# A change to a kernel

A Trainium2 kernel in Tile for eight cores. Each change is traced through the code before it is run; then its result is given, and at the end why.

## The inputs

From the reference program:

~~~python
kernel_name = 'mk_xattn_ffn_d1_seqx_r4_6c2756'
~~~

The reference program's inputs, by name, type and shape, before any split over the cores:

~~~text
x: bfloat16 [8, 256, 256]
ctx_1024: bfloat16 [8, 256, 256]
L0_xattn_wq: bfloat16 [256, 256]
L0_xattn_bq: bfloat16 [256]
L0_xattn_wk: bfloat16 [256, 256]
L0_xattn_bk: bfloat16 [256]
L0_xattn_wv: bfloat16 [256, 256]
L0_xattn_bv: bfloat16 [256]
L0_ffn_wqkv: bfloat16 [2, 256, 1536]
L0_ffn_q_scale: bfloat16 [2, 64]
L0_ffn_k_scale: bfloat16 [2, 64]
L0_ffn_wo: bfloat16 [2, 512, 256]
L0_ffn_ln_g: bfloat16 [2, 256]
L0_ffn_ln_b: bfloat16 [2, 256]
L0_ffn_w1: bfloat16 [2, 256, 1364]
L0_ffn_b1: bfloat16 [2, 1364]
L0_ffn_w2: bfloat16 [2, 682, 256]
L0_ffn_b2: bfloat16 [2, 256]
~~~

## The kernel

This version passes the check below.

~~~python
import numpy as np
import ml_dtypes
import concourse.bass as bass
import concourse.tile as tile
from concourse import mybir
BF = mybir.dt.bfloat16
F32 = mybir.dt.float32
ALU = mybir.AluOpType
ACTF = mybir.ActivationFunctionType
AX = mybir.AxisListType
NEG = -1e30
HID = 682
def input_shard_spec():
    core = ("core_a", "core_b", "hbm")
    return {"x": (core, None, None), "ctx_1024": (core, None, None)}
def _consts():
    bf = ml_dtypes.bfloat16
    p = np.arange(128)
    parts = {}
    parts["ident"] = np.eye(128)
    pm = np.zeros((128, 2))
    pm[:, 0] = (p // 16) % 2 == 0
    pm[:, 1] = (p // 16) % 2 == 1
    parts["pmask"] = pm
    sel32 = np.zeros((128, 16))
    for g in range(4):
        for h in range(16):
            sel32[32 * g + h, h] = -1.0
    sel64 = np.zeros((128, 8))
    for g in range(2):
        for h in range(8):
            sel64[64 * g + h, h] = -1.0
    parts["sel32"] = sel32
    parts["sel64"] = sel64
    parts["m_up"] = np.where(p[None, :] >= p[:, None], 0.0, NEG)
    parts["m_lo"] = np.where(p[None, :] <= p[:, None], 0.0, NEG)
    half = np.arange(0, 64, 2, dtype=np.float64)
    inv = 1.0 / 10000.0 ** (half / 64)
    t = np.arange(256, dtype=np.float64)
    fr = t[:, None] * inv[None, :]
    fr = np.concatenate([fr, fr], -1)
    base = (half + 0.4 * 64) / (1.4 * 64)
    power = (t - 128) / 64.0
    sc = base[None, :] ** power[:, None]
    sc = np.concatenate([sc, sc], -1)
    sgn = np.where(np.arange(64) < 32, 1.0, -1.0)[None, :]
    cos, sin = np.cos(fr), np.sin(fr) * sgn
    tabs = np.stack([cos * sc * 8.0, sin * sc * 8.0, cos / sc, sin / sc], 1)
    parts["tabs"] = tabs.reshape(2, 128, 256).transpose(1, 0, 2).reshape(128, 512)
    offs, o = {}, 0
    for k, v in parts.items():
        offs[k] = (o, o + v.shape[1])
        o += v.shape[1]
    packed = np.concatenate(list(parts.values()), axis=1).astype(bf)
    return packed, offs
SCHED = (
    (
        "000000a000b00011111100000000000011111101010101010101010101010101010101010101010101010101010101010101"
        "0101010101010101010101010101010101010101010101010101010101010101010101010101010101010101010101010101"
        "010101010101010101010101010101010101010101010101010101010"
    ),
    (
        "1111111111111111f"
    ),
    (
        "11111"
    ),
)
def kernel(tc, ins, outs):
    nc = tc.nc
    out = outs[0]
    packed, offs = _consts()
    d_packed = nc.inline_tensor(packed, name="c_packed")
    with (
        tc.tile_pool(name="const", bufs=1) as cp,
        tc.tile_pool(name="work", bufs=1) as wp,
        tc.tile_pool(name="stat", bufs=4) as sp,
        tc.tile_pool(name="small", bufs=1, space=bass.MemoryType.PSUM) as ps,
    ):
        def small(t, slot, shape, dt=F32):
            return ps.tile(shape, dt, tag=f"s{slot}{t}", name=f"s{slot}{t}")
        def order(later, earlier):
            tc.add_manual_dep(later.ins, earlier.ins.name, mybir.DependencyInfo(mybir.DependencyClass.NoSync, mybir.DependencyReason.DATA), reason="order")
        state = {"last": None, "set": None}
        def act(o, i, f, any_set=False, **kw):
            if any_set:
                return nc.scalar.activation(o, i, f, **kw)
            want = "gelu_and_others" if f == ACTF.Gelu else "natural_log_exp_and_others"
            if state["set"] != want:
                ld = nc.scalar.preload_act_table_set(want)
                for prev in state["last"] or ():
                    order(ld, prev)
                state["set"], state["ld"], state["last"] = want, ld, []
            ins_ = nc.scalar.activation(o, i, f, **kw)
            order(ins_, state["ld"])
            state["last"].append(ins_)
            return ins_
        x_sb = cp.tile([128, 2, 256], BF, name="x_sb")
        ctx_sb = cp.tile([128, 2, 256], BF, name="ctx_sb")
        ncol = packed.shape[1]
        cpk = cp.tile([128, ncol], BF, name="cpk")
        K = {k: cpk[:, a:b] for k, (a, b) in offs.items()}
        ident = K["ident"]
        def one(r, n=128):
            return ident[:, r:r + 1].broadcast_to([128, n])
        wq = cp.tile([128, 2, 256], BF, name="wq")
        wk = cp.tile([128, 2, 256], BF, name="wk")
        wv = cp.tile([128, 2, 256], BF, name="wv")
        srow = cp.tile([128, 128], BF, name="srow")
        bk_r = cp.tile([128, 256], BF, name="bk_r")
        bq_r = cp.tile([128, 256], BF, name="bq_r")
        bv_r = cp.tile([128, 256], BF, name="bv_r")
        vrow = cp.tile([128, 128], BF, name="vrow")
        b1row = cp.tile([128, 2, 1536], BF, name="b1row")
        onec = cp.tile([128, 1], BF, name="onec")
        nc.vector.memset(onec[:], 1.0)
        junk = cp.tile([128, 512], BF, name="junk")
        nc.vector.memset(junk[:], 0.0)
        nc.vector.memset(bk_r[:], 0.0)
        nc.gpsimd.memset(bv_r[:], 0.0)
        nc.gpsimd.memset(bq_r[:], 0.0)
        lnb = cp.tile([128, 1], F32, name="lnb")
        nc.vector.memset(lnb[:], 16.0 * float(np.log(2.0)))
        eps = cp.tile([128, 1], F32, name="eps")
        nc.vector.memset(eps[:], 1e-5)
        mhalf = cp.tile([128, 16], F32, name="mhalf")
        nc.vector.memset(mhalf[:], -0.5)
        nc.vector.memset(srow[:], 0.0)
        nc.vector.memset(vrow[:], 0.0)
        nc.vector.memset(b1row[:], 0.0)
        nc.vector.memset(b1row[0:1, :, HID:HID + 1], 0.125)
        nc.vector.memset(b1row[0:1, :, 768 + HID:768 + HID + 1], 8.0)
        def wload(e, t, src):
            e.dma_start(out=t, in_=src.rearrange("(k p) n -> p k n", p=128))
        c0 = offs["pmask"][1]
        nc.sync.dma_start(out=x_sb[:], in_=ins["x"][0].rearrange("(t p) d -> p t d", p=128))
        nc.scalar.dma_start(out=ctx_sb[:], in_=ins["ctx_1024"][0].rearrange("(t p) d -> p t d", p=128))
        nc.sync.dma_start(out=cpk[:, 0:c0], in_=d_packed[:, 0:c0])
        wload(nc.scalar, wk[:], ins["L0_xattn_wk"][:, :])
        nc.sync.dma_start(out=bk_r[0:1, :], in_=ins["L0_xattn_bk"][:].unsqueeze(0))
        wload(nc.scalar, wv[:], ins["L0_xattn_wv"][:, :])
        nc.sync.dma_start(out=bv_r[0:1, :], in_=ins["L0_xattn_bv"][:].unsqueeze(0))
        wload(nc.sync, wq[:], ins["L0_xattn_wq"][:, :])
        nc.sync.dma_start(out=bq_r[0:1, :], in_=ins["L0_xattn_bq"][:].unsqueeze(0))
        W = []
        for l in range(2):
            w = {}
            w["qkv"] = cp.tile([128, 2, 1536], BF, name=f"wqkv{l}")
            w["wo"] = cp.tile([128, 4, 256], BF, name=f"wo{l}")
            w["w1"] = cp.tile([128, 2, 1536], BF, name=f"w1{l}")
            w["w2"] = cp.tile([128, 6, 256], BF, name=f"w2{l}")
            nc.gpsimd.memset(w["w1"][:, :, HID:768], 0.0)
            nc.gpsimd.memset(w["w1"][:, :, 768 + HID:1536], 0.0)
            nc.gpsimd.memset(w["w2"][:, 5, :], 0.0)
            W.append(w)
        for l in range(2):
            w = W[l]
            if l == 0:
                nc.sync.dma_start(out=srow[0:1, :], in_=ins["L0_ffn_q_scale"][:, :].flatten().unsqueeze(0))
                nc.sync.dma_start(out=srow[1:2, :], in_=ins["L0_ffn_k_scale"][:, :].flatten().unsqueeze(0))
                nc.sync.dma_start(out=cpk[:, c0:ncol], in_=d_packed[:, c0:ncol])
                nc.sync.dma_start(out=vrow[0:4, :], in_=ins["L0_ffn_ln_g"][:, :].rearrange("l (c p) -> (l c) p", p=128))
                nc.sync.dma_start(out=vrow[4:8, :], in_=ins["L0_ffn_ln_b"][:, :].rearrange("l (c p) -> (l c) p", p=128))
                for j in range(2):
                    nc.sync.dma_start(out=b1row[0:1, :, 768 * j:768 * j + HID], in_=ins["L0_ffn_b1"][:, HID * j:HID * j + HID].unsqueeze(0))
            wload(nc.sync, w["qkv"][:], ins["L0_ffn_wqkv"][l])
            wload(nc.sync, w["wo"][:], ins["L0_ffn_wo"][l])
            for j in range(2):
                wload(nc.sync, w["w1"][:, :, 768 * j:768 * j + HID], ins["L0_ffn_w1"][l][:, HID * j:HID * j + HID])
            wload(nc.sync, w["w2"][:, 0:5, :], ins["L0_ffn_w2"][l][0:640])
            nc.sync.dma_start(out=w["w2"][0:42, 5, :], in_=ins["L0_ffn_w2"][l][640:682])
            nc.sync.dma_start(out=w["w2"][42:43, 5, :], in_=ins["L0_ffn_b2"][l:l + 1, :])
        def ln_apply(dst, src, mu, rs):
            nc.vector.tensor_scalar(dst, src, mu, rs, op0=ALU.subtract, op1=ALU.mult)
        mm = nc.tensor.matmul
        def warm(dst, src, n):
            for _ in range(n):
                mm(dst, src[:, 0:128], src, start=True, stop=True)
        recs = cp.tile([128, 64], F32, name="recs")
        ctxT = wp.tile([128, 2, 256], BF, name="ctxT")
        xnT = wp.tile([128, 2, 256], BF, name="xnT")
        xn = wp.tile([128, 2, 256], BF, name="xn")
        pmf = wp.tile([128, 2], F32, name="pmf")
        kT = wp.tile([128, 2, 2, 256], BF, name="kT")
        qT = wp.tile([128, 2, 256], BF, name="qT")
        vA = wp.tile([128, 2, 16, 17], BF, name="vA")
        nc.gpsimd.memset(vA[:, :, :, 16:17], 1.0)
        vec = wp.tile([128, 8], F32, name="vec")
        def prep_vec():
            pvec = small(1, "A", [128, 128], BF)
            nc.tensor.transpose(pvec[:], vrow[:], ident)
            nc.vector.tensor_copy(vec[:], pvec[:, 0:8])
        E = mybir.EngineType
        x1 = wp.tile([128, 2, 256], F32, name="x1")
        XTs = [wp.tile([128, 2, 258], BF, name=f"XT{l}") for l in range(2)]
        ys = [wp.tile([128, 256], BF, name=f"y{t}") for t in range(2)]
        L = []
        for l in range(2):
            d = {}
            d["oT"] = wp.tile([128, 4, 258], BF, name=f"oT{l}")
            nc.gpsimd.memset(d["oT"][:, :, 0:1], 0.0)
            nc.gpsimd.memset(XTs[l][:, :, 0:1], 0.0)
            d["vB"] = wp.tile([128, 2, 8, 65], BF, name=f"vB{l}")
            nc.gpsimd.memset(d["vB"][:, :, :, 64:65], 1.0)
            d["tb"] = wp.tile([128, 2, 2, 2, 64], BF, name=f"tb{l}")
            d["hat"] = [None, None]
            L.append(d)
        ld = nc.scalar.preload_act_table_set("natural_log_exp_and_others")
        state["set"], state["ld"], state["last"] = "natural_log_exp_and_others", ld, []
        def prep_tab():
            pq_ = small(0, "A", [128, 2, 2, 64])
            for j in range(2):
                mm(pq_[:, j], one(j), srow[:], start=True, stop=True)
            tv = K["tabs"].rearrange("p (t j a d) -> p t j a d", t=2, j=2, a=2)
            for l in range(2):
                for j in range(2):
                    nc.vector.tensor_tensor(L[l]["tb"][:, :, j], tv[:, :, j], pq_[:, j, l, None, None, :].broadcast_to([128, 2, 2, 64]), op=ALU.mult)
        def chain(t, exact=False):
            a, b = 128 * t, 128 * t + 128
            def stat(shape, name, dt=F32):
                return sp.tile(shape, dt, name=f"{name}_{t}")
            def ln(src, dst):
                st, ag, rs = stat([128, 6], "st"), stat([128, 2], "ag"), stat([128, 1], "rs")
                nc.vector.bn_stats(st[:], src)
                yield
                nc.vector.bn_aggr(ag[:], st[:])
                yield
                nc.vector.tensor_scalar(ag[:, 1:2], ag[:, 1:2], 1e-5, None, op0=ALU.add)
                yield
                nc.gpsimd.tensor_tensor(rs[:], ag[:, 1:2], mhalf[:, 0:1], op=ALU.pow)
                yield
                ln_apply(dst, src, ag[:, 0:1], rs[:])
                yield
            if exact:
                mx = stat([128, 16], "mx")
                mxb = stat([128, 4, 32], "mxb", BF)
                nc.vector.memset(mxb[:], 0.0)
                for c in range(2):
                    for gp in range(2):
                        b0 = 8 * c + 4 * gp
                        for par in range(2):
                            u = small(t, "CD"[par], [128, 2, 256])
                            for gi in range(2):
                                g = 2 * gp + gi
                                sl = slice(32 * g, 32 * g + 32)
                                mm(u[:, gi, :], qT[sl, c, a:b], kT[sl, par, c, :], start=True, stop=True)
                            nc.vector.tensor_reduce(mx[:, b0:b0 + 4].rearrange("p (a b) -> p b a", b=2)[:, par], u[:], axis=AX.X, op=ALU.max)
                nc.vector.tensor_copy(mxb[:, :, 0:16], mx[:, None, :].broadcast_to([128, 4, 16]))
                pm = small(t, "A", [128, 128], BF)
                nc.tensor.transpose(pm[:], mxb[:].rearrange("p a b -> p (a b)"), ident)
                mT = wp.tile([128, 128], BF, name=f"mT{t}")
                nc.vector.tensor_copy(mT[:], pm[:])
            P = wp.tile([128, 2, 2, 2, 2, 2, 128], BF, name=f"P{t}")
            for gp in range(2):
                for kt in range(2):
                    u = [small(kt, z, [128, 2, 2, 128]) for z in "CD"]
                    for c in range(2):
                        for par in range(2):
                            for gi in range(2):
                                g = 2 * gp + gi
                                sl = slice(32 * g, 32 * g + 32)
                                mm(u[gi][:, c, par, :], kT[sl, par, c, 128 * kt:128 * kt + 128], qT[sl, c, a:b], start=True, stop=not exact)
                                if exact:
                                    h = 8 * c + 2 * g + par
                                    mm(u[gi][:, c, par, :], K["sel32"][sl, h:h + 1].broadcast_to([32, 128]), mT[sl, :], start=False, stop=True)
                    yield
                    for gi in range(2):
                        act(P[:, kt, gp, gi], u[gi][:], ACTF.Exp, scale=0.25)
                        yield
            po = small(t, "A", [128, 16, 32])
            for gg in range(2):
                for c in range(2):
                    for h in range(8 * c + 4 * gg, 8 * c + 4 * gg + 4):
                        g, par = (h % 8) // 2, h % 2
                        for kt in range(2):
                            mm(po[:, h, 0:17], P[:, kt, g // 2, g % 2, c, par, :], vA[:, kt, h, :], start=(kt == 0), stop=(kt == 1))
                yield
            rec = recs[:, 16 * t:16 * t + 16]
            nc.vector.reciprocal(rec, po[:, :, 16])
            yield
            tmp = stat([128, 16, 16], "tmp")
            nc.vector.tensor_tensor(tmp[:], po[:, :, 0:16], rec[:, :, None].broadcast_to([128, 16, 16]), op=ALU.mult)
            yield
            nc.vector.tensor_tensor(x1[:, t, :], tmp[:].rearrange("p h d -> p (h d)"), x_sb[:, t, :], op=ALU.add)
            yield
            Xb = stat([128, 256], "Xb", BF)
            yield from ln(x1[:, t, :], Xb[:])
            pt = small(t, "B", [128, 2, 128], BF)
            for c in range(2):
                nc.tensor.transpose(pt[:, c, :], Xb[:, 128 * c:128 * c + 128], ident)
            yield
            nc.vector.tensor_copy(XTs[0][:, :, 1 + a:1 + b], pt[:])
            yield
            for l in range(2):
                w, d, XT = W[l], L[l], XTs[l]
                oT, vB, tb = d["oT"], d["vB"], d["tb"]
                hs = (XT[:, 0, 1 + a:1 + b], XT[:, 1, a:b])
                u = [small(t, "B", [128, 512]), small(t, "A", [128, 512])]
                pvv = small(t, "C", [128, 512])
                raw = wp.tile([128, 2, 8, 64], BF, name=f"raw{l}{t}")
                sq = wp.tile([128, 16, 64], BF, name=f"sq{l}{t}")
                fl = "p h d -> p (h d)"
                for dst, j in ((u[1], 1), (u[0], 0), (pvv, 2)):
                    for k in range(2):
                        mm(dst[:], hs[k], w["qkv"][:, k, 512 * j:512 * j + 512], start=(k == 0), stop=(k == 1))
                    yield
                    if j == 1:
                        nc.scalar.copy(raw[:, 1].rearrange(fl), u[1][:])
                        yield
                        nc.vector.tensor_tensor(sq[:, 8:16], raw[:, 1], raw[:, 1], op=ALU.mult)
                        yield
                    elif j == 0:
                        nc.scalar.copy(raw[:, 0].rearrange(fl), u[0][:])
                        yield
                        nc.vector.tensor_tensor(sq[:, 0:8], raw[:, 0], raw[:, 0], op=ALU.mult)
                        yield
                nc.scalar.copy(vB[:, t, :, 0:64], pvv[:].rearrange("p (h d) -> p h d", d=64))
                yield
                uA = wp.tile([128, 2, 8, 64], BF, name=f"uA{l}{t}")
                uB = wp.tile([128, 2, 8, 64], BF, name=f"uB{l}{t}")
                n2 = stat([128, 16], "n2")
                rn = stat([128, 16, 2], "rn", BF)
                sf = stat([128, 16, 32], "sf", BF)
                def half(e, hf):
                    si, so = slice(32 * hf, 32 * hf + 32), slice(32 - 32 * hf, 64 - 32 * hf)
                    e.tensor_tensor(uB[:, :, :, so], raw[:, :, :, si], tb[:, t, :, 1, None, si].broadcast_to([128, 2, 8, 32]), op=ALU.mult)
                nc.vector.tensor_tensor(sf[:], sq[:, :, 0:32], sq[:, :, 32:64], op=ALU.add)
                yield
                for hf in range(2):
                    half(nc.gpsimd, hf)
                    yield
                nc.vector.tensor_reduce(n2[:], sf[:], axis=AX.X, op=ALU.add)
                yield
                nc.vector.tensor_scalar(n2[:], n2[:], 1e-24, None, op0=ALU.max)
                yield
                act(n2[:], n2[:], ACTF.Ln, scale=float(2.0 ** 32))
                yield
                act(rn[:], n2[:, :, None].broadcast_to([128, 16, 2]), ACTF.Exp, scale=-0.5, bias=lnb[:])
                yield
                nc.vector.tensor_tensor(uA[:], raw[:], tb[:, t, :, 0, None, :].broadcast_to([128, 2, 8, 64]), op=ALU.mult)
                yield
                ud = None if exact else [small(t, z, [128, 4, 128]) for z in "CD"]
                def mask(dsts, m):
                    for par in range(2):
                        mm(dsts[par], ident, K[m][:, None, :].broadcast_to([128, 4, 128]), start=True, stop=False)
                if not exact:
                    mask([z[:] for z in ud], "m_up")
                    yield
                nc.vector.tensor_tensor(uA[:], uA[:], uB[:], op=ALU.add)
                yield
                ht = wp.tile([128, 16, 64], BF, name=f"ht{l}{t}")
                hf_ = ht[:].rearrange("p h d -> p (h d)")
                hat = wp.tile([128, 8, 128], BF, name=f"hat{l}{t}")
                nc.vector.tensor_tensor(ht[:].rearrange("p h (a b) -> p h a b", b=2), uA[:].rearrange("p j h (a b) -> p (j h) a b", b=2), rn[:, :, None, :].broadcast_to([128, 16, 32, 2]), op=ALU.mult)
                yield
                pts = []
                for j in (1, 0):
                    pt = small(t, "AB"[j], [128, 4, 128], BF)
                    pts.append(pt)
                    for c in range(4):
                        nc.tensor.transpose(pt[:, c, :], hf_[:, 512 * j + 128 * c:512 * j + 128 * c + 128], ident)
                    yield
                nc.scalar.copy(hat[:, 4:8], pts[0][:])
                yield
                nc.vector.tensor_copy(hat[:, 0:4], pts[1][:])
                yield
                d["hat"][t] = hat
                if exact:
                    mxs = []
                    for bl in range(t + 1):
                        u = [small(t, z, [128, 4, 128]) for z in "CD"]
                        for par in range(2):
                            mm(u[par][:], ident, K["m_lo" if bl == t else "m_up"][:, None, :].broadcast_to([128, 4, 128]), start=True, stop=False)
                        for c in range(4):
                            for par in range(2):
                                sl = slice(64 * par, 64 * par + 64)
                                mm(u[par][:, c, :], hat[sl, c, :], d["hat"][bl][sl, 4 + c, :], start=False, stop=(c == 3))
                        mx = stat([128, 4, 2], "lmx")
                        for par in range(2):
                            nc.vector.tensor_reduce(mx[:, :, par], u[par][:], axis=AX.X, op=ALU.max)
                        mxs.append(mx)
                    if t:
                        nc.vector.tensor_max(mxs[0][:], mxs[0][:], mxs[1][:])
                    mxb = stat([128, 2, 64], "lmxb", BF)
                    nc.vector.memset(mxb[:], 0.0)
                    nc.vector.tensor_copy(mxb[:, :, 0:8], mxs[0][:].rearrange("p c par -> p (c par)")[:, None, :].broadcast_to([128, 2, 8]))
                    pm = small(t, "A", [128, 128], BF)
                    nc.tensor.transpose(pm[:], mxb[:].rearrange("p a b -> p (a b)"), ident)
                    mT = wp.tile([128, 128], BF, name=f"mT{t}")
                    nc.vector.tensor_copy(mT[:], pm[:])
                    ud = [small(t, z, [128, 4, 128]) for z in "CD"]
                    mask([z[:] for z in ud], "m_up")
                P = wp.tile([128, t + 1, 2, 4, 128], BF, name=f"lP{l}{t}")
                def scores(dsts, bl):
                    kh = d["hat"][bl]
                    for c in range(4):
                        for par in range(2):
                            sl = slice(64 * par, 64 * par + 64)
                            mm(dsts[par][:, c, :], kh[sl, 4 + c, :], hat[sl, c, :], start=False, stop=(c == 3 and not exact))
                            if exact:
                                h = 2 * c + par
                                mm(dsts[par][:, c, :], K["sel64"][sl, h:h + 1].broadcast_to([64, 128]), mT[sl, :], start=False, stop=(c == 3))
                scores([z[:] for z in ud], t)
                yield
                for par in range(2):
                    act(P[:, t, par], ud[par][:], ACTF.Exp)
                    yield
                if t:
                    us = [small(t, z, [128, 4, 128]) for z in "AB"]
                    mask([us[0][:], us[1][:]], "m_lo")
                    yield
                    scores([us[0][:], us[1][:]], 0)
                    yield
                    for par in range(2):
                        act(P[:, 0, par], us[par][:], ACTF.Exp)
                        yield
                bls = (1, 0) if t else (0,)
                ro = 32 + 16 * l + 8 * t
                o = wp.tile([128, 4, 2, 64], BF, name=f"o{l}{t}")
                pos = []
                for par in range(2):
                    po = small(t, "CD"[par], [128, 4, 128])
                    pos.append(po)
                    for c in range(4):
                        for bl in bls:
                            mm(po[:, c, 0:65], P[:, bl, par, c, :], vB[:, bl, 2 * c + par, :], start=(bl == bls[0]), stop=(bl == 0))
                    yield
                for par in range(2):
                    po = pos[par]
                    rec = recs[:, ro + 4 * par:ro + 4 * par + 4]
                    nc.vector.reciprocal(rec, po[:, :, 64])
                    yield
                    nc.vector.tensor_tensor(o[:, :, par], po[:, :, 0:64], rec[:, :, None].broadcast_to([128, 4, 64]), op=ALU.mult)
                    yield
                pt = small(t, "A", [128, 4, 128], BF)
                for c in range(4):
                    nc.tensor.transpose(pt[:, c, :], o[:, c].rearrange("p a d -> p (a d)"), ident)
                yield
                nc.scalar.copy(oT[:, :, 1 + a:1 + b], pt[:])
                yield
                ph = small(t, "B", [128, 256])
                for hv in range(2):
                    cs = slice(128 * hv, 128 * hv + 128)
                    s0 = 1 if hv == 0 else 0
                    mm(ph[:, cs], XT[:, hv, s0 + a:s0 + b], ident, start=True, stop=False)
                    for k in range(4):
                        mm(ph[:, cs], oT[:, k, s0 + a:s0 + b], w["wo"][:, k, cs], start=False, stop=(k == 3))
                yield
                hn = stat([128, 256], "hn", BF)
                lng = ln(ph[:], hn[:])
                next(lng)
                yield
                pr = small(t, "A", [128, 256])
                if l == 0:
                    px = pr[:].rearrange("p (c q) -> p c q", c=2)
                    for c in range(2):
                        cs = slice(128 * c, 128 * c + 128)
                        mm(px[:, c, :], ident, XT[:, c, 1 + a:1 + b], start=(c == 0), stop=False)
                        for k in range(4):
                            mm(px[:, c, :], w["wo"][:, k, cs], oT[:, k, 1 + a:1 + b], start=False, stop=False)
                else:
                    for k in range(4):
                        mm(pr[:], oT[:, k, 1 + a:1 + b], w["wo"][:, k, :], start=(k == 0), stop=False)
                    for c in range(2):
                        mm(pr[:, 128 * c:128 * c + 128], XT[:, c, 1 + a:1 + b], ident, start=False, stop=False)
                yield
                yield from lng
                hT = wp.tile([128, 2, 128], BF, name=f"hT{l}{t}")
                pts = [small(t, "BC"[c], [128, 128], BF) for c in range(2)]
                for c in range(2):
                    nc.tensor.transpose(pts[c][:], hn[:, 128 * c:128 * c + 128], ident)
                yield
                for c in range(2):
                    g_, b_ = vec[:, 2 * l + c:2 * l + c + 1], vec[:, 4 + 2 * l + c:5 + 2 * l + c]
                    if c:
                        act(hT[:, c, :], pts[c][:], ACTF.Identity, scale=g_, bias=b_, any_set=True)
                    else:
                        nc.vector.tensor_scalar(hT[:, c, :], pts[c][:], g_, b_, op0=ALU.mult, op1=ALU.add)
                    yield
                at = wp.tile([128, 6, 128], BF, name=f"at{l}{t}")
                gl = wp.tile([128, 6, 128], BF, name=f"gl{l}{t}")
                for h3 in range(2):
                    ks = slice(3 * h3, 3 * h3 + 3)
                    ug = small(t, "CB"[h3], [128, 3, 128])
                    ua = small(t, "DC"[h3], [128, 3, 128])
                    for j, u in ((1, ug), (0, ua)):
                        for i in range(3):
                            col = 768 * j + 128 * (3 * h3 + i)
                            for k in range(2):
                                mm(u[:, i, :], w["w1"][:, k, col:col + 128], hT[:, k, :], start=(k == 0), stop=False)
                            mm(u[:, i, :], b1row[:, l, col:col + 128], one(0), start=False, stop=True)
                        yield
                        if j == 1:
                            act(gl[:, ks, :], u[:], ACTF.Gelu)
                            yield
                    nc.vector.tensor_tensor(at[:, ks, :], ua[:], gl[:, ks, :], op=ALU.mult)
                    yield
                for ks in ((0, 1, 2), (3, 4, 5)):
                    for k in ks:
                        if l == 0:
                            for c in range(2):
                                mm(px[:, c, :], w["w2"][:, k, 128 * c:128 * c + 128], at[:, k, :], start=False, stop=(k == 5 and c == 1))
                        else:
                            mm(pr[:], at[:, k, :], w["w2"][:, k, :], start=False, stop=(k == 5))
                    yield
                if l == 0:
                    nc.scalar.copy(XTs[1][:, :, 1 + a:1 + b], px)
                else:
                    nc.vector.tensor_tensor(ys[t][:], pr[:], x1[:, t, :], op=ALU.add)
                yield
        ch = [chain(0), chain(1)]
        def vproj(pv, t):
            for k in range(2):
                mm(pv[:, t, :], ctxT[:, k, 128 * t:128 * t + 128], wv[:, k, :], start=(k == 0), stop=False)
            mm(pv[:, t, :], one(0), bv_r[:], start=False, stop=True)
        evs = [cp.tile([128, 8, 256], BF, name=f"every{t}") for t in range(2)]
        engs = [nc.sync, nc.scalar]
        ok = cp.tile([128, 64], F32, name="ok")
        okm = cp.tile([128, 1], BF, name="okm")
        okg = cp.tile([1, 1], F32, name="okg")
        fl_my = cp.tile([1, 2], BF, name="fl_my")
        fl_all = cp.tile([1, 8, 2], BF, name="fl_all")
        bad = cp.tile([1, 1], mybir.dt.int32, name="bad")
        def gather(t):
            cuts = (0, 128) if t == 0 else (0, 64, 128)
            parts = [slice(a, b) for a, b in zip(cuts, cuts[1:])]
            with tc.collective(replica_groups=[list(range(8))], shared_outs=[evs[t][p] for p in parts], sems=len(parts)) as cc:
                for p, sem in zip(parts, cc.sems):
                    cc.remote_dma_broadcast_einops(evs[t][p], ys[t][p], remote_sem=sem, repeat="R p f -> S p R f")
                for p, sem in zip(parts, cc.sems):
                    cc.wait_inc(sem, 16, acquire=[evs[t][p]])
            for i, p in enumerate(parts):
                n_ = 2 if t == 0 else 1
                for h in range(n_):
                    rk = slice(8 // n_ * h, 8 // n_ * (h + 1))
                    rows_ = slice(128 * t + p.start, 128 * t + p.stop)
                    engs[(h + i) % 2].dma_start(out=out[rk, rows_, :].rearrange("r p d -> p r d"), in_=evs[t][p, rk, :])
        def advance(i):
            try:
                next(ch[i])
                return True
            except StopIteration:
                return False
        def flags():
            nc.vector.tensor_scalar(ok[:], recs[:], 2.0 ** -90, None, op0=ALU.is_ge)
            nc.vector.scalar_tensor_tensor(ok[:], recs[:], 2.0 ** 60, ok[:], op0=ALU.is_le, op1=ALU.mult)
            nc.vector.tensor_reduce(okm[:], ok[:], axis=AX.X, op=ALU.min)
            pc = small(0, "A", [1, 1])
            mm(pc[:], okm[:], onec[:], start=True, stop=True)
            nc.vector.tensor_scalar(fl_my[:], pc[:].broadcast_to([1, 2]), 127.5, None, op0=ALU.is_ge)
        def flag_send():
            with tc.collective(replica_groups=[list(range(8))], shared_outs=[fl_all[:]], sems=1) as cc:
                cc.remote_dma_broadcast_einops(fl_all[:], fl_my[:], remote_sem=cc.sems[0], repeat="R p f -> S p R f")
                cc.wait_inc(cc.sems[0], 16, acquire=[fl_all[:]])
        pvt = []
        def token(c):
            if c in "01":
                next(ch[int(c)], None)
            elif c == "a":
                pvt.append(small(1, "B", [128, 2, 256]))
                vproj(pvt[0], 0)
            elif c == "b":
                vproj(pvt[0], 1)
                nc.vector.tensor_copy(vA[:, :, :, 0:16], pvt[0][:].rearrange("p t (h d) -> p t h d", d=16))
            elif c == "f":
                flags()
        with tc.manual_schedule(engines={E.PE, E.DVE, E.Activation, E.Pool}):
            st, ag, rs = (sp.tile([128, 2, n], F32, name=f"h{n}") for n in (6, 2, 1))
            for t in range(2):
                nc.vector.bn_stats(st[:, t], x_sb[:, t, :])
            for t in range(2):
                nc.vector.bn_aggr(ag[:, t], st[:, t])
            act(rs[:], ag[:, :, 1:2], ACTF.Ln, bias=eps[:])
            act(rs[:], rs[:], ACTF.Exp, scale=-0.5)
            warm(small(0, "C", [128, 512])[:], junk[:], 7)
            pt = small(0, "A", [128, 2, 256], BF)
            for t in range(2):
                for c in range(2):
                    nc.tensor.transpose(pt[:, c, 128 * t:128 * t + 128], ctx_sb[:, t, 128 * c:128 * c + 128], ident)
            nc.scalar.copy(ctxT[:], pt[:])
            nc.vector.tensor_copy(pmf[:], K["pmask"])
            for t in range(2):
                ln_apply(xn[:, t, :], x_sb[:, t, :], ag[:, t, 0:1], rs[:, t])
            pt2 = small(0, "B", [128, 2, 256], BF)
            for t in range(2):
                for c in range(2):
                    nc.tensor.transpose(pt2[:, c, 128 * t:128 * t + 128], xn[:, t, 128 * c:128 * c + 128], ident)
            nc.vector.tensor_copy(xnT[:], pt2[:])
            pk = small(1, "A", [128, 2, 256])
            for c in range(2):
                for k in range(2):
                    mm(pk[:, c, :], wk[:, k, 128 * c:128 * c + 128], ctxT[:, k, :], start=(k == 0), stop=False)
                mm(pk[:, c, :], bk_r[:, 128 * c:128 * c + 128], one(0, 256), start=False, stop=True)
            act(kT[:, 0], pk[:], ACTF.Copy, scale=pmf[:, 0:1], any_set=True)
            nc.vector.tensor_scalar(kT[:, 1], pk[:], pmf[:, 1:2], None, op0=ALU.mult)
            pq = small(0, "C", [128, 2, 256])
            for c in range(2):
                for k in range(2):
                    mm(pq[:, c, :], wq[:, k, 128 * c:128 * c + 128], xnT[:, k, :], start=(k == 0), stop=False)
                mm(pq[:, c, :], bq_r[:, 128 * c:128 * c + 128], one(0, 256), start=False, stop=True)
            nc.scalar.copy(qT[:], pq[:])
            prep_vec()
            prep_tab()
            for c in SCHED[0]:
                token(c)
        gather(0)
        with tc.manual_schedule(engines={E.PE, E.DVE, E.Activation, E.Pool}):
            for c in SCHED[1]:
                token(c)
        flag_send()
        with tc.manual_schedule(engines={E.PE, E.DVE, E.Activation, E.Pool}):
            for c in SCHED[2]:
                token(c)
        gather(1)
        nc.vector.tensor_reduce(okg[:], fl_all[:, :, 0], axis=AX.X, op=ALU.min)
        nc.vector.tensor_scalar(bad[:], okg[:], 0.5, None, op0=ALU.is_lt)
        flag = nc.values_load(bad[:], min_val=0, max_val=1)
        with tc.If(flag > 0, preferred_fallthrough_block=False):
            state["set"], state["last"] = None, None
            ex = [chain(0, True), chain(1, True)]
            more = True
            while more:
                r = [next(g, "end") for g in ex]
                more = "end" not in r
            for t in range(2):
                gather(t)
~~~

## The check

Each version is built for the chip and then run in the instruction-level simulator with its race detector on. The run must end, and the outputs must be finite and agree with the reference within bounds. A version can fail by a data race, a semaphore race, a deadlock, NaN or inf, wrong values, a read of memory that it has not written, or a refusal by the build. The simulator fills memory that was never written with NaN and refuses most reads of bytes that still belong to an earlier tile. Tile gives a tile its slot at its first write; tiles of one tag take their slots in the order in which the code first writes them, while other ready work may be reordered; a deadlock over slots is found when the kernel is built.

## Change 1, to the kernel above

~~~diff
--- before.py
+++ after.py
@@ -55,9 +55,9 @@
     return packed, offs
 SCHED = (
     (
-        "000000a000b00011111100000000000011111101010101010101010101010101010101010101010101010101010101010101"
-        "0101010101010101010101010101010101010101010101010101010101010101010101010101010101010101010101010101"
-        "010101010101010101010101010101010101010101010101010101010"
+        "00000000a00000010b1011111100000000000111110101100111010101011001100101010110010011001011010101100101"
+        "1001000111011001010101001101010101001101010101010111000011100101000111100101010101010101011001100100"
+        "10110101011011000101011001010011001101001011010101010100110110010"
     ),
     (
         "1111111111111111f"
@@ -253,19 +253,18 @@
             P = wp.tile([128, 2, 2, 2, 2, 2, 128], BF, name=f"P{t}")
             for gp in range(2):
                 for kt in range(2):
-                    u = [small(kt, z, [128, 2, 2, 128]) for z in "CD"]
                     for c in range(2):
+                        u = small(kt, "CD"[c], [128, 2, 2, 128])
                         for par in range(2):
                             for gi in range(2):
                                 g = 2 * gp + gi
                                 sl = slice(32 * g, 32 * g + 32)
-                                mm(u[gi][:, c, par, :], kT[sl, par, c, 128 * kt:128 * kt + 128], qT[sl, c, a:b], start=True, stop=not exact)
+                                mm(u[:, gi, par, :], kT[sl, par, c, 128 * kt:128 * kt + 128], qT[sl, c, a:b], start=True, stop=not exact)
                                 if exact:
                                     h = 8 * c + 2 * g + par
-                                    mm(u[gi][:, c, par, :], K["sel32"][sl, h:h + 1].broadcast_to([32, 128]), mT[sl, :], start=False, stop=True)
-                    yield
-                    for gi in range(2):
-                        act(P[:, kt, gp, gi], u[gi][:], ACTF.Exp, scale=0.25)
+                                    mm(u[:, gi, par, :], K["sel32"][sl, h:h + 1].broadcast_to([32, 128]), mT[sl, :], start=False, stop=True)
+                        yield
+                        act(P[:, kt, gp, c], u[:], ACTF.Exp, scale=0.25)
                         yield
             po = small(t, "A", [128, 16, 32])
             for gg in range(2):
@@ -273,7 +272,7 @@
                     for h in range(8 * c + 4 * gg, 8 * c + 4 * gg + 4):
                         g, par = (h % 8) // 2, h % 2
                         for kt in range(2):
-                            mm(po[:, h, 0:17], P[:, kt, g // 2, g % 2, c, par, :], vA[:, kt, h, :], start=(kt == 0), stop=(kt == 1))
+                            mm(po[:, h, 0:17], P[:, kt, g // 2, c, g % 2, par, :], vA[:, kt, h, :], start=(kt == 0), stop=(kt == 1))
                 yield
             rec = recs[:, 16 * t:16 * t + 16]
             nc.vector.reciprocal(rec, po[:, :, 16])
~~~

### Trace

1. The diff, hunk by hunk.
 - `SCHED[0]` is replaced by a new token string. It alters the interleaving of the two chains and the places of `a` and `b`; `SCHED[1]` and `SCHED[2]` stay.
 - The cross-attention score loop now takes one `u` per `c`, `small(kt, "CD"[c], [128, 2, 2, 128])`, tags `s{kt}C`/`s{kt}D`, indexed `[gi, par]`. Before, the pair of tiles was indexed by `gi`.
 - The Exp now writes `P[:, kt, gp, c]`, with a yield after each `c`'s matmuls and after each Exp.
 - The read for `po` becomes `P[:, kt, g // 2, c, g % 2, par, :]`.

2. Do the token counts still finish the chains? The score part now yields 2 gp × 2 kt × 2 c × 2 = 16 times, against 12 before.
 - Up to layer 0: 16 + 2 (po) + 3 (rec, tmp, x1) + 5 (ln) + 2 = 28.
 - Each layer: 55 yields for t=0, and 59 for t=1 with its extra block (mask, scores, two Exps).
 - Totals: 28 + 110 = 138 for chain 0, and 28 + 118 = 146 for chain 1.
 - The new string has 100 + 100 + 65 = 265 characters. Its ones by line are 43, 49 and 33, which is 125; its zeros are 55, 51 and 32, which is 138; plus `a` and `b`.
 - Chain 0 gets exactly 138, so `ys[0]` is written before `gather(0)`. Chain 1 gets 125 + 16 + 5 = 146.

 The counts agree, and `ys[1]` is written before `gather(1)`.

3. Is `vA` filled before `po` reads it? `po`'s first matmuls are in chain 0's step 17. Ahead of `b` stand 8 zeros, then `00000010` with 7 zeros and one 1: 15 chain 0 steps and one chain 1 step. The copy into `vA[:, :, :, 0:16]` in token `b` therefore precedes step 17, and column 16 comes from the memset. Closed.

4. Can the shared score tags deadlock or mix tiles? Chain 0 writes and reads in the pairs (1,2) s0C, (3,4) s0D, (5,6) s1C, (7,8) s1D, then the same four again for gp=1 in steps 9 to 16.
 - Chain 1's step 1 writes s0C after chain 0's step 14, and chain 0 read its last s0C tile in step 10.
 - After `b`, `10111111` runs chain 1 step 2, chain 0 step 16 (the last s1D Exp), then chain 1 steps 3 to 8. Step 7 writes s1D after that Exp.
 - Chain 0 then runs 17 to 27, and chain 1 runs 9 to 13 on s0C, s0D, s1C.
 - Chain 0 next needs s0C for `pvv` at step 35. Chain 1 reaches its steps 14, 15 and 16 before chain 0's step 30, so its scores are over.
 - `pq` in s0C is read by `nc.scalar.copy(qT[:], pq[:])` earlier still. `pvt` in s1B is read at `b`, well before chain 1's `pt` at its step 27.

 Along `SCHED`, every reuse follows the earlier tile's last read in program order. No slot cycle is formed.

5. Does chain 1 ever read chain 0 data before it exists? `hs` for t=1 reads `XT[:, 1, 128:256]`, whose column 128 chain 0 writes at step 28. Chain 1 starts that at step 29, when chain 0 has passed 31. Chain 0's `hat` for layer 0 is set at step 51, and chain 1 needs it at step 56. For layer 1 the numbers are 106 and 115; `XTs[1]` is written at 83 and needed at 88. The lead is 14 after the early run, 12 at the end of line 1, 14 at the end of line 2 and 13 at the end, so chain 0 stays ahead. `flags` reads `recs` when chain 1 is at 141, and its last reciprocal is in step 121 or so.

6. Are the `P` indices consistent? The tile's dims after the partition are kt, gp, c, gi, par, 128. `u[:, gi, par, :]` under `P[:, kt, gp, c]` is head h = 8c + 2(2gp + gi) + par. The reader uses g = (h % 8) // 2, g // 2 = gp, c, g % 2 = gi, par. Head 13 gives c=1, g=2, gp=1, gi=0, par=1, which matches. All of `u` (2 × 2 × 128 × 4 B = 2048 B) is written by four matmuls before the Exp. One tile fills one bank.

7. Does `start=True` on four matmuls in one bank lose anything? Each non-exact region gets one matmul with start and stop, so nothing accumulates. In the exact branch the accumulating matmul directly follows its own start. Values are intact in issue order.

8. Do the four matmuls into one bank come from different row tiles? The loop is `for par`, `for gi`, with `g = 2 * gp + gi` and `sl = slice(32 * g, 32 * g + 32)`.
 - For gp=0, kt=0, c=0 the sequence is: par 0 gi 0 on partitions 0:32 into `u[:, 0, 0]`; par 0 gi 1 on 32:64 into `u[:, 1, 0]`; then the same two for par 1.
 - For gp=1 the operands are 64:96 and 96:128.
 - K is 32, so the operands' start partition selects the row tile: rows 0 and 32, then 64 and 96.
 - Both outputs cover all 128 partitions of the same bank, s0C.

 Before the change, gi 0 went to the C bank and gi 1 to the D bank, so each bank received one row tile only. Now neighbouring matmuls on different row tiles write the same bank and quadrants.

9. Does anything order them? The Trainium skill's page "TensorE: Matmul & The Clock Gate" says matmuls in distinct row groups run concurrently, starting about 4 ns apart, so issue order on the queue keeps them apart in neither time nor bank. Its page "PSUM — Partial Sum Buffer" says different row tiles may not access one bank at the same time, that software must synchronise them, and that such writes raise a collision, with wrong sums at small widths. Each write here is 128 fp32 columns wide. Tile places no wait between two TensorE instructions in one tile; they get queue order only. No line in the loop sits between gi 0 and gi 1, and both chains run it. The suspicion stands.

10. Does unchanged code do the same on the executed path? `scores` in the layers puts par 0 (rows 0:64) and par 1 (rows 64:128) in different tiles, `dsts[par]`, so each bank sees one row tile. The exact maximum loop `mm(u[:, gi, :], qT[sl, c, a:b], ...)` does mix row tiles in one bank, but it lies in the branch under `tc.If(flag > 0)`, which is not taken while the flags are in range. It shows nothing about the executed path.

11. Weighing. Token counts, slots, indices and cross-chain order all close. What remains is step 8: in every score group of both chains, from the first one, two TensorE writes from different row tiles meet in one PSUM bank with nothing ordering them. It needs no particular schedule. The forecast is a data race in the form of a PSUM bank conflict; the doubt is whether the simulator's detector reports row-tile overlap between TensorE writes.

Verdict before the run: it fails with a data race (chance of passing: 25 in 100).

### Result

The version failed with a data race.

~~~text
concourse.bass_interp.WorkerRaceCondition: Worker process crashed during simulation: 1 (exit code 1), 2 (exit code 1), 3 (exit code 1), 4 (exit code 1), 5 (exit code 1), 6 (exit code 1), 7 (exit code 1), 8 (exit code 1)
Worker 1 raised bass_rust.PsumBankConflict: PSUM bank conflict (core 0): PE WRITE(sC0_278) and the earlier PE WRITE(sC0_278) both use PSUM bank 0, partitions 0-31, and nothing orders them: the earlier instruction is PE instruction #62 and engine PE is only synchronized with PE instructions through #54. PSUM collision: two Tensor Engine matmuls from different row tiles (stationary operands at SBUF partitions 0 and 32, tiling mode 32x128) write the same PSUM bank quadrant (partitions 0-127 and 0-127) without ordering. The PE array runs different row tiles of one tiling mode concurrently; on trn2 [cut]
Prior Instruction I-279 :  PE Matmult wait:S[Activation_88]>=5 out=[dt.float32@sC0_278_set:[[512, 128], [1, 128]]] in=[dt.bfloat16@qT_186_set:[[512, 32], [1, 128]], dt.bfloat16@kT_185_set:[[1024, 32], [1, 128]]] start_tensor_calc=True stop_tensor_calc=True tile_size=(32, 128) tile_position=(0, 0) ldweights=False  layer=timed_kernel
Current Instruction I-280 :  PE Matmult out=[dt.float32@sC0_278_set+256:[[512, 128], [1, 128]]] in=[dt.bfloat16@qT_186_set+16384:[[512, 32], [1, 128]], dt.bfloat16@kT_185_set+32768:[[1024, 32], [1, 128]]] start_tensor_calc=True stop_tensor_calc=True tile_size=(32, 128) tile_position=(32, 0) ldweights=False  layer=timed_kernel
Prior Instruction Traceback:
File "kernel.py", line 604, in kernel
token(c)
File "kernel.py", line 557, in token
next(ch[int(c)], None)
File "kernel.py", line 262, in chain
mm(u[:, gi, par, :], kT[sl, par, c, 128 * kt:128 * kt + 128], qT[sl, c, a:b], start=True, stop=not exact)
Curr
~~~

## Trying a fix

Step 8 found it: I-279 and I-280 are its par 0, gi 0 and gi 1 matmuls, tile positions (0, 0) and (32, 0), the second at `sC0_278_set+256`. The repair here gives each bank one `gi`; the exact maximum loop gets this too.

~~~diff
--- before.py
+++ after.py
@@ -239,11 +239,11 @@
                     for gp in range(2):
                         b0 = 8 * c + 4 * gp
-                        for par in range(2):
-                            u = small(t, "CD"[par], [128, 2, 256])
-                            for gi in range(2):
-                                g = 2 * gp + gi
-                                sl = slice(32 * g, 32 * g + 32)
-                                mm(u[:, gi, :], qT[sl, c, a:b], kT[sl, par, c, :], start=True, stop=True)
-                            nc.vector.tensor_reduce(mx[:, b0:b0 + 4].rearrange("p (a b) -> p b a", b=2)[:, par], u[:], axis=AX.X, op=ALU.max)
+                        for gi in range(2):
+                            u = small(t, "CD"[gi], [128, 2, 256])
+                            g = 2 * gp + gi
+                            sl = slice(32 * g, 32 * g + 32)
+                            for par in range(2):
+                                mm(u[:, par, :], qT[sl, c, a:b], kT[sl, par, c, :], start=True, stop=True)
+                            nc.vector.tensor_reduce(mx[:, b0 + 2 * gi:b0 + 2 * gi + 2], u[:], axis=AX.X, op=ALU.max)
                 nc.vector.tensor_copy(mxb[:, :, 0:16], mx[:, None, :].broadcast_to([128, 4, 16]))
                 pm = small(t, "A", [128, 128], BF)
@@ -254,16 +254,16 @@
             for gp in range(2):
                 for kt in range(2):
-                    for c in range(2):
-                        u = small(kt, "CD"[c], [128, 2, 2, 128])
-                        for par in range(2):
-                            for gi in range(2):
-                                g = 2 * gp + gi
-                                sl = slice(32 * g, 32 * g + 32)
-                                mm(u[:, gi, par, :], kT[sl, par, c, 128 * kt:128 * kt + 128], qT[sl, c, a:b], start=True, stop=not exact)
+                    for gi in range(2):
+                        u = small(kt, "CD"[gi], [128, 2, 2, 128])
+                        g = 2 * gp + gi
+                        sl = slice(32 * g, 32 * g + 32)
+                        for c in range(2):
+                            for par in range(2):
+                                mm(u[:, c, par, :], kT[sl, par, c, 128 * kt:128 * kt + 128], qT[sl, c, a:b], start=True, stop=not exact)
                                 if exact:
                                     h = 8 * c + 2 * g + par
-                                    mm(u[:, gi, par, :], K["sel32"][sl, h:h + 1].broadcast_to([32, 128]), mT[sl, :], start=False, stop=True)
-                        yield
-                        act(P[:, kt, gp, c], u[:], ACTF.Exp, scale=0.25)
+                                    mm(u[:, c, par, :], K["sel32"][sl, h:h + 1].broadcast_to([32, 128]), mT[sl, :], start=False, stop=True)
+                        yield
+                        act(P[:, kt, gp, gi], u[:], ACTF.Exp, scale=0.25)
                         yield
             po = small(t, "A", [128, 16, 32])
@@ -273,5 +273,5 @@
                         g, par = (h % 8) // 2, h % 2
                         for kt in range(2):
-                            mm(po[:, h, 0:17], P[:, kt, g // 2, c, g % 2, par, :], vA[:, kt, h, :], start=(kt == 0), stop=(kt == 1))
+                            mm(po[:, h, 0:17], P[:, kt, g // 2, g % 2, c, par, :], vA[:, kt, h, :], start=(kt == 0), stop=(kt == 1))
                 yield
             rec = recs[:, 16 * t:16 * t + 16]
~~~

Each score bank now takes four matmuls of one `g`, hence one row tile; a later `g` in that bank waits for the Exp that reads the earlier tile. The loop still yields 16 times in the same tag order, so `SCHED[0]` and its totals of 138 and 146 stand. The `po` read follows the index order. The risks are a fault that the early stop hid and the rewritten maximum loop, which is built but not executed. Both look small. Chance of passing: 91 in 100.

The patched version passed the check.

The run confirms that one row tile per score bank, with the Exp between successive `g`, clears the conflict; it was not run on a chip. It is a cure. Given up is the tile per `c`; the finer steps and `SCHED[0]` stay. The rewritten maximum loop is not proven. The exact branch needs another mend: `while more` stops when chain 0 ends, before chain 1 rewrites `ys[1]`.

## Why change 1 failed

The rule is in the message and in the skill page on PSUM: two row tiles of one tiling mode may not write one bank quadrant unordered. Queue order does not count, because row tiles run concurrently.

Before the change `u[gi][:, c, par, :]` gave each `gi` its own bank, and a reused bank waited for the Exp that read the old tile.

A chip would be harmed: the PSUM page measured error 1004 from 4 fp32 columns per matmul.

The trace in hindsight. Steps 8 and 9 decided it, by the reported cause.

False or loose details:
- Step 5, "is set at step 51": the data is written there, but `d["hat"][t] = hat` follows that yield and runs in step 52. Its "106" for layer 1 is likewise 107. Chain 1 needs them at 56 and 115, so the closure holds.
- Step 5, "in step 121 or so": chain 1's last reciprocal is at 87 + 35 = 122, still before `flags` at 141.
- Steps 1, 4 and 8, the tag names `s0C`, `s1D` and the like: `small` forms `s{slot}{t}`, so the tags are `sC0`, `sD1` and so on, as the message prints. The slots meant are the right ones.
- Step 10, "so each bank sees one row tile": the matmul through `ident` in `mask` also writes each of those banks, on all 128 rows. It is no second row tile of the 64-row mode, so the comparison with step 8 holds.
- Step 8, "each bank received one row tile only": the C bank took row tile 0 at gp=0 and 64 at gp=1, ordered by the Exp between them.

The totals 138, 146 and 125 recount correctly. The result settles step 11's doubt: the detector does report row-tile overlap. The mixed row tiles of step 10's exact loop stood in the kernel before the change too; the patched version separates them by `gi`, in a branch that the flags leave untaken.

To carry over. When matmuls on 32-row or 64-row slices are regrouped over PSUM tiles, list the row start of every matmul that writes each bank quadrant, and require an ordering other than PE queue order between different row tiles of one tiling mode.
